# A change to a kernel

A Trainium2 kernel in raw Bass. Each change is traced through the code before it is run; then its result is given, and at the end why.

## The inputs

The reference program's inputs, by name, type and shape:

~~~text
x: float32 [16, 256, 128]
ctx_1024: float32 [16, 1601, 128]
L0_attn_Wq: float32 [128, 128]
L0_attn_bq: float32 [128]
L0_attn_Wk: float32 [128, 128]
L0_attn_bk: float32 [128]
L0_attn_Wv: float32 [128, 128]
L0_attn_bv: float32 [128]
L0_attn_Wo: float32 [128, 128]
L0_attn_bo: float32 [128]
L0_xattn_prefix_k: float32 [10, 128]
L0_xattn_prefix_v: float32 [10, 128]
L0_ffn_wg: float32 [64, 128]
L0_ffn_shared_w1: float32 [768, 128]
L0_ffn_shared_w2: float32 [128, 384]
L0_ffn_expert_w1: float32 [64, 768, 128]
L0_ffn_expert_w2: float32 [64, 128, 384]
~~~

## The kernel

This version passes the check below. Parts that the changes do not touch are left out, as marked.

~~~python
from contextlib import ExitStack
import numpy as np
import concourse.bass as bass
from concourse import mybir
F32 = mybir.dt.float32
BF16 = mybir.dt.bfloat16
I32 = mybir.dt.int32
ALU = mybir.AluOpType
ACT = mybir.ActivationFunctionType
AX = mybir.AxisListType
P = 128
BATCHES, SEQ, DIM = 16, 256, 128
TOKENS = BATCHES * SEQ
TILES = TOKENS // P
CTX, PREFIX = 1601, 10
KEYS = CTX + PREFIX
KCH = -(-KEYS // P)
KLAST = KEYS - (KCH - 1) * P
CLAST = CTX - (KCH - 1) * P
EXPERTS, TOPK, CAP, FFN = 64, 8, 160, 384
FCH = FFN // P
SLOTS = EXPERTS * CAP
HALF = CAP // 2
SPARE = CAP
ZROWS = 76
ROW = DIM + EXPERTS + 1
EPS = 1e-5
STEP = 4
RING = 8
BANK = 512
CHOSEN = 16384
FLOAT_EPS = float(np.finfo(np.float32).eps)
FAR = 1.0e6
EW = 2 * FFN + FCH * DIM
C_ID, C_MASK, C_TRI, C_BASE = 0, P, 2 * P, 3 * P
C_COS = C_BASE + EXPERTS
C_SIN = C_COS + 2 * SEQ
C_END = C_SIN + 2 * SEQ
def constants():
# ... lines 40 to 44 left out
    for w, scale in enumerate((np.float32(DIM) ** -0.5, 1.0)):
# ... lines 46 to 50 left out
    return c
def wait(eng, sem, value):
    if isinstance(value, int) and value <= 0:
        return
    eng.wait_ge(sem, value)
def wait_apart(eng, met, sem, value):
    if isinstance(value, int):
        return wait(eng, sem, value)
    value = eng.to_reg(value)
    eng.wait_ge(met, 1)
    eng.wait_ge(sem, value)
class Chain:
    def __init__(self, eng, sem, item, per):
        self.eng, self.sem, self.base, self.per, self.n = eng, sem, item * per, per, 0
    def __call__(self, instruction, met=None):
        instruction.then_inc(self.sem, 1)
        self.n += 1
        self.need(self.n, met)
    def mark(self, instruction):
        instruction.then_inc(self.sem, 1)
        self.n += 1
        return self.n
    def need(self, n, met=None):
        if met is not None:
            wait_apart(self.eng, met, self.sem, self.base + n)
        else:
            self.eng.wait_ge(self.sem, self.base + n)
    def end(self):
        assert self.n == self.per, (self.n, self.per)
def decoder_layer(nc, x, ctxT, ctxN, preT, preV, wqkvo, bcol, bo, wgT, sw, ew, cst, out):
    slots = nc.dram_tensor("slots", [SLOTS, ROW], F32, kind="Internal").ap()
    acc1 = nc.dram_tensor("acc1", [TOKENS + SPARE, DIM], F32, kind="Internal").ap()
    es = ExitStack()
    with es:
        def sb(name, shape, dt=F32):
            return es.enter_context(nc.sbuf_tensor(name, shape, dt))
        def sem(name):
            return es.enter_context(nc.semaphore(name))
        X = sb("X", [P, TILES, DIM])
        x3T = sb("x3T", [P, TOKENS])
        C = sb("C", [P, C_END])
        ident = C[:, C_ID:C_ID + P]
        W = sb("W", [P, 6, DIM])
        bias = sb("bias", [P, 5])
        bo_all = sb("bo_all", [P, DIM])
        WG = sb("WG", [P, EXPERTS])
        SW = sb("SW", [P, EW])
        mhalf = sb("mhalf", [P, 2 * STEP])
        tri = sb("tri", [P, P], BF16)
        ones = sb("ones", [P, P], BF16)
        chosen = sb("chosen", [P, P], BF16)
        maskb = sb("maskb", [P, P], BF16)
        identb = sb("identb", [P, P], BF16)
        st1 = sb("st1", [P, 4, 6])
        mv1 = sb("mv1", [P, 4, 2])
        rs1 = sb("rs1", [P, 4])
        vv1 = sb("vv1", [P, 4])
        bv_all = sb("bv_all", [P, P])
        xn = sb("xn", [P, 4, DIM])
        xnT = sb("xnT", [P, 2, SEQ])
        rc = sb("rc", [P, 2, 2 * SEQ])
        rsn = sb("rsn", [P, 2, 2 * SEQ])
        qk = sb("qk", [P, 2, 2 * SEQ])
        v1 = sb("v1", [P, STEP, SEQ])
        pr = sb("pr", [P, 2, 3 * P])
        nm1 = sb("nm1", [P, 2, 2])
        sm1 = sb("sm1", [P, STEP, 2])
# ... lines 118 to 120 left out
        KT = sb("KT", [P, 2, KEYS])
        V = sb("V", [P, 2, KCH, DIM])
# ... lines 123 to 152 left out
        before = sb("before", [P, 2, EXPERTS], BF16)
# ... lines 154 to 161 left out
        o3 = pe2f[:, FCH * BANK:FCH * BANK + 2 * BANK].rearrange("p (a n c) -> p a n c", a=2, n=4)
        g3 = pTf[:, 0:2 * FCH * BANK].rearrange("p (a j c) -> p a j c", a=2, j=FCH)
        EWT = sb("EWT", [P, STEP, EW])
# ... lines 165 to 167 left out
        xeT = sb("xeT", [P, 2, CAP])
        sil4 = sb("sil4", [P, 2, FCH * CAP])
        g4 = sb("g4", [P, 2, FCH * CAP])
        yT = sb("yT", [P, 2, CAP])
        yr = sb("yr", [HALF, STEP, 2, DIM])
        ps = es.enter_context(nc.psum_tensor("ps", [P, 8, BANK], F32))
        s_x0 = sem("s_x0")
        s_x1 = sem("s_x1")
        s_attn = sem("s_attn")
        s_ffn = sem("s_ffn")
        s_bvw = sem("s_bvw")
        s_kvfix = sem("s_kvfix")
        s_blank = sem("s_blank")
        s_tok0 = sem("s_tok0")
        s_fill = sem("s_fill")
        s_ready = sem("s_ready")
        s_poolc = sem("s_poolc")
        a_x = sem("a_x")
        a_stats = sem("a_stats")
        a_rstd = sem("a_rstd")
        a_xn = sem("a_xn")
        a_xnTp = sem("a_xnTp")
        a_xnT = sem("a_xnT")
        a_qkp = sem("a_qkp")
        a_vp = sem("a_vp")
        a_rope = sem("a_rope")
        a_qk = sem("a_qk")
        a_v = sem("a_v")
        a_sc = sem("a_sc")
# ... lines 197 to 202 left out
        a_oT = sem("a_oT")
        a_outp = sem("a_outp")
        a_x1 = sem("a_x1")
# ... lines 206 to 227 left out
        b_x3T = sem("b_x3T")
        b_lg = sem("b_lg")
        b_lmax = sem("b_lmax")
        b_lexp = sem("b_lexp")
        b_mask = sem("b_mask")
        b_rank = sem("b_rank")
        b_rkd = sem("b_rkd")
# ... lines 235 to 239 left out
        d_gate = sem("d_gate")
        d_up = sem("d_up")
        d_sil = sem("d_sil")
        d_g = sem("d_g")
        d_y = sem("d_y")
        d_o = sem("d_o")
        d_st = [sem("d_st0"), sem("d_st1")]
# ... lines 247 to 257 left out
        e_y = sem("e_y")
        e_add = [sem("e_add0"), sem("e_add1")]
        f_add = sem("f_add")
        def tile_of(t):
            return X[:, bass.ds(t, 1), :].rearrange("p a c -> p (a c)")
        block = es.enter_context(nc.Block())
        @block.sync
        def _(sp):
            xt = x.rearrange("(n p) c -> p n c", p=P)
            first = 2 * STEP
            sp.dma_start(X[:, 0:first, :], xt[:, 0:first, :]).then_inc(s_x0, 16)
            sp.dma_start(C[:, :], cst).then_inc(s_attn, 16)
            sp.dma_start(W[:, :, :], wqkvo).then_inc(s_attn, 16)
            sp.dma_start(bias[:, :], bcol).then_inc(s_attn, 16)
            sp.dma_start(bo_all[:, :], bo.to_broadcast([P, DIM])).then_inc(s_attn, 16)
            sp.dma_start(X[:, first:TILES, :], xt[:, first:TILES, :]).then_inc(s_x1, 16)
            sp.dma_start(WG[:, :], wgT).then_inc(s_ffn, 16)
            sp.dma_start(SW[:, :], sw).then_inc(s_ffn, 16)
            for p in range(2):
                sp.dma_start(KT[:, p, CTX:KEYS], preT).then_inc(s_kvfix, 16)
                sp.dma_start(V[CLAST:KLAST, p, KCH - 1, :], preV).then_inc(s_kvfix, 16)
            def load_ctx(b, p, after):
                if after:
                    sp.wait_ge(b_sc, 4 * (b - 1))
                sp.dma_start(KT[:, p, 0:CTX], ctxT[b]).then_inc(k_in[p], 16)
                if after:
                    sp.wait_ge(b_pv, 2 * (b - 1))
                whole = (KCH - 1) * P
                src = ctxN[b]
                sp.dma_start(V[:, p, 0:KCH - 1, :], src[0:whole, :].rearrange("(n p) c -> p n c", p=P))\
                    .then_inc(v_in[p], 16)
                sp.dma_start(V[0:CLAST, p, KCH - 1, :], src[whole:CTX, :]).then_inc(v_in[p], 16)
# ... lines 290 to 292 left out
            for h in range(2):
                sp.dma_start(slots.rearrange("(n h p) c -> h p n c", h=2, p=HALF)[h],
                             blank[:, h, :].unsqueeze(1).to_broadcast([HALF, EXPERTS, ROW])).then_inc(s_fill, 16)
            rest = (TOKENS + SPARE) // ZROWS
            sp.dma_start(acc1.rearrange("(n p) c -> p n c", p=ZROWS),
# ... lines 298 to 300 left out
            with sp.Fori(1, BATCHES // 2) as k:
                for p in range(2):
                    load_ctx(2 * k + p, p, True)
            def load_expert(e, i, after):
                if after:
                    sp.wait_ge(e_yTp, e - STEP + 1)
                sp.dma_start(EWT[:, i, :], ew[e]).then_inc(w_in[i], 16)
            def load_rows(e, i):
                sp.dma_start(er[:, i, :, :], slots[bass.ds(e * CAP, CAP), :].rearrange("(h p) c -> p h c", h=2))\
                    .then_inc(r_in[i], 16)
            for i in range(STEP):
                load_expert(i, i, False)
            ov = out[0:TOKENS, :].rearrange("(n p) c -> p n c", p=P)
            with sp.Fori(0, TOKENS // BANK // 2) as k:
                for p in range(2):
                    sp.wait_ge(d_o, 2 * k + p + 1)
                    sp.dma_start(ov[:, bass.ds(8 * k + 4 * p, 4), :], o3[:, p, :, :]).then_inc(d_st[p], 16)
            for i in range(RING):
                sp.wait_ge(b_scat[i], 16 * (TOPK * TILES // RING + 1))
            for i in range(STEP):
                load_rows(i, i)
            with sp.Fori(1, EXPERTS // STEP) as k:
                for i in range(STEP):
                    load_expert(k * STEP + i, i, True)
                    sp.wait_ge(e_xTp, (k - 1) * STEP + i + 1)
                    sp.wait_ge(e_row, (k - 1) * STEP + i + 1)
                    load_rows(k * STEP + i, i)
        @block.gpsimd
        def _(pool):
            last_slot, last_row = pool.to_reg(SLOTS - 1), pool.to_reg(TOKENS + SPARE - 1)
            pool.memset(ones[:, :], 1.0)
            pool.memset(mhalf[:, :], -0.5).then_inc(a_norm2, 1)
            pool.memset(before[:, :, :], 0.0).then_inc(s_poolc, 1)
            pool.memset(blank[:, :, :], 0.0).then_inc(s_poolc, 1)
            pool.wait_ge(s_poolc, 2)
            pool.iota(blank[:, :, ROW - 1:ROW].bitcast(I32), pattern=[[HALF, 2], [0, 1]], base=TOKENS,
                      channel_multiplier=1).then_inc(s_blank, 1)
            pool.iota(tok0[:, :], pattern=[[P, RING]], base=-P * RING, channel_multiplier=1).then_inc(s_tok0, 1)
            pool.wait_ge(s_tok0, 1)
            for i in range(RING):
                pool.dma_start(rows[:, i, ROW - 1:ROW].bitcast(I32), tok0[:, i:i + 1]).then_inc(b_scat[i], 16)
            def period(b, r, k, lo, hi):
                if lo <= -2:
                    n = 2 * (r % 2)
                    pool.wait_ge(a_stats, b + 3)
                    pool.tensor_tensor(rs1[:, n:n + 2], vv1[:, n:n + 2], mhalf[:, 0:2], ALU.pow).then_inc(a_rstd, 1)
                if lo <= -1 <= hi:
                    if isinstance(b, int) and b == -1:
                        pool.wait_ge(s_bvw, 3)
                    pool.wait_ge(a_xn, b + 2)
                    xb = X[:, bass.ds(2 * (b + 1), 2), :]
                    pool.tensor_tensor(xb, xb, bo_all[:, :].unsqueeze(1).to_broadcast([P, 2, DIM]), ALU.add)\
                        .then_inc(a_x, 1)
                if lo <= 0 <= hi:
                    pool.wait_ge(a_rope, 2 * b + 2)
                    wait(pool, a_sc, b - 1)
                    pool.tensor_tensor(qk[:, r % 2, :], rc[:, r % 2, :], rsn[:, r % 2, :], ALU.add).then_inc(a_qk, 1)
                if r == STEP - 1 and lo <= 4 <= hi:
                    wait_apart(pool, s_blank, a_stats2, b - 3)
                    pool.tensor_scalar(ms2[:, :], mv2[:, :, 0], -1.0, None, ALU.mult).then_inc(a_neg2, 1)
                    rs = rs2[:, bass.ds(2 * (b - 7), 2 * STEP)]
                    pool.tensor_tensor(rs, vv2[:, :], mhalf[:, :], ALU.pow).then_inc(a_rstd2, 1)
                    pool.wait_ge(a_neg2, k)
                    pool.wait_ge(a_rstd2, k)
                    pool.tensor_tensor(nm2[:, bass.ds(2 * (b - 7), 2 * STEP)], ms2[:, :], rs, ALU.mult)\
                        .then_inc(a_norm2, 1)
            periods(pool, period, BATCHES, 2, 4)
            def scatter(t, r, ks):
                wait_apart(pool, s_blank, b_idx, t + 1)
                for k in ks:
                    pool.indirect_dma_start(slots, bass.IndirectOffsetOnAxis(ap=idx[:, r, k:k + 1], axis=0),
                                            rows[:, r, :], None, bounds_check=last_slot, oob_is_err=False)\
                        .then_inc(b_scat[r], 16)
            def period(t, r, floor, lo, hi):
                if lo <= 4 <= hi:
                    scatter(t - 4, (r - 4) % RING, range(TOPK))
            pool.wait_ge(s_fill, 64)
            tiles(pool, period)
            def add(e, i, k):
                if not (isinstance(e, int) and e < 2):
                    pool.wait_ge(e_add[i % 2], 32 * (2 * k + i // 2))
                wait_apart(pool, s_blank, e_y, e + 1)
                for h in range(2):
                    acc = out if i % 2 == 0 else acc1
                    pool.indirect_dma_start(
                        acc, bass.IndirectOffsetOnAxis(ap=tok4[:, i, h:h + 1].bitcast(I32), axis=0),
                        yr[:, i, h, :], None, bounds_check=last_row, oob_is_err=True,
                        compute_op=ALU.add).then_inc(e_add[i % 2], 16)
            for p in range(2):
                pool.wait_ge(d_st[p], 16 * (TOKENS // BANK // 2))
            for i in range(STEP):
                add(i, i, 0)
# ... lines 393 to 395 left out
            for p in range(2):
                pool.wait_ge(e_add[p], 32 * (EXPERTS // 2))
            pool.dma_start(out[0:TOKENS, :].rearrange("(p r) c -> p (r c)", p=P),
                           acc1[0:TOKENS, :].rearrange("(p r) c -> p (r c)", p=P),
# ... lines 400 to 402 left out
        def _(pe):
            pe.wait_ge(s_attn, 4 * 16)
            mm, tr = pe.matmul, pe.transpose
            pe.wait_ge(s_bvw, 1)
            mm(ps[:, 6, 0:DIM], bv_all[:, :], W[:, 5, :], start=True, stop=True).then_inc(s_bvw, 1)
            pe.wait_ge(s_ready, 1)
            def period(b, r, k, lo, hi):
                p, o = r % 2, 1 - r % 2
                if isinstance(b, int) and b == 0:
                    pe.wait_ge(s_bvw, 3)
                if lo <= 0 <= hi:
                    pe.wait_ge(a_xnT, b + 1)
                    wait(pe, a_rope, 2 * b)
                    for w in range(2):
                        for i in range(2):
                            last = mm(ps[:, w, i * SEQ:(i + 1) * SEQ], W[:, 2 * w + i, :], xnT[:, p, :],
                                      start=True, stop=True)
                        last.then_inc(a_qkp, 1)
                    wait(pe, a_v, b)
                    for i in range(2):
                        last = mm(ps[:, 2, i * P:(i + 1) * P], xnT[:, p, i * P:(i + 1) * P], W[:, 4, :],
                                  start=True, stop=True)
                    last.then_inc(a_vp, 1)
                if lo <= -1 <= hi:
                    pe.wait_ge(a_xn, b + 2)
                    wait(pe, a_xnT, b + 1)
                    for i in range(2):
                        last = tr(ps[:, 7, i * P:(i + 1) * P], xn[:, 2 * o + i, :], ident)
                    last.then_inc(a_xnTp, 1)
                if lo <= 1 <= hi:
                    pe.wait_ge(a_qk, b)
                    wait(pe, a_exp, b - 1)
                    for q0, c0, width in ((0, 0, P), (P, P, SEQ)):
                        mm(ps[:, 3, c0:c0 + width], qk[:, o, q0:q0 + P], qk[:, o, SEQ:SEQ + width],
                           start=True, stop=False)
                        last = mm(ps[:, 3, c0 + q0:c0 + q0 + P], identb[:, :], maskb[:, :], start=False, stop=True)
                    last.then_inc(a_sc, 1)
                if lo <= 2 <= hi:
                    pe.wait_ge(a_exp, b - 1)
                    wait(pe, a_prT, b - 2)
                    for i in range(3):
                        last = tr(ps[:, 4, i * P:(i + 1) * P], pr[:, p, i * P:(i + 1) * P], ident)
                    last.then_inc(a_prTp, 1)
                if lo <= 3 <= hi:
                    pe.wait_ge(a_prT, b - 2)
                    pe.wait_ge(a_v, b - 2)
                    wait(pe, a_oT, b - 3)
                    v = v1[:, (r + 1) % STEP, :]
                    mm(ps[:, 5, 0:SEQ], v[:, 0:P], prT[:, o, 0:SEQ], start=True, stop=False)
                    mm(ps[:, 5, P:SEQ], v[:, P:SEQ], prT[:, o, SEQ:3 * P], start=False, stop=True).then_inc(a_oTp, 1)
                if lo <= 4 <= hi:
                    pe.wait_ge(a_oT, b - 3)
                    if isinstance(b, int):
                        wait(pe, a_x1, b - 4)
                    for i in range(2):
                        last = mm(ps[:, 6, i * P:(i + 1) * P], oT[:, p, i * P:(i + 1) * P], W[:, 5, :],
                                  start=True, stop=True)
                    last.then_inc(a_outp, 1)
            periods(pe, period, BATCHES, 2, 4)
            def period(t, r, floor, lo, hi):
                if isinstance(t, int) and t == 1:
                    pe.wait_ge(a_x1, BATCHES)
                p, o = r % 2, 1 - r % 2
                batch = (r // 2) % 2
                before_batch = ((r - 1) // 2) % 2
                def scores(half):
                    for i in range(2 * half, 2 * half + 2):
                        c0, c1 = i * BANK, min(KEYS, (i + 1) * BANK)
                        last = mm(ps[:, i, 0:c1 - c0], q2T[:, p, :], KT[:, batch, c0:c1], start=True, stop=True)
                    last.then_inc(b_sc, 1)
                def transposed(gr):
                    wait(pe, b_exp, t)
                    if gr == 1:
                        wait(pe, b_pTd, t - 1)
                    if gr == 2:
                        wait(pe, b_pTa, t)
                    if gr == 3:
                        wait(pe, b_pTb, t)
                    for n in range(4 * gr, min(KCH, 4 * gr + 4)):
                        w = P if n < KCH - 1 else KLAST
                        last = tr(ps[0:w, 4 + gr % 2, (n % 4) * P:(n % 4 + 1) * P], pe2[:, o, n * P:n * P + w], ident)
                    last.then_inc(b_pTp, 1)
                def values(n0, n1):
                    for n in range(n0, n1):
                        w = P if n < KCH - 1 else KLAST
                        last = mm(ps[:, 6, 0:DIM], pT[0:w, o, n * P:(n + 1) * P], V[0:w, before_batch, n, :],
                                  start=(n == 0), stop=(n == KCH - 1))
                    return last
                if lo <= 4 <= hi:
                    wait(pe, b_mask, t - 3)
                    wait(pe, b_lexp, t - 3)
                    mm(ps[:, 7, 0:EXPERTS], tri[:, :], mask[:, p, :], start=True, stop=False)
                    mm(ps[:, 7, 0:EXPERTS], chosen[:, :], mask[:, p, :], start=False, stop=False)
                    mm(ps[:, 7, 0:EXPERTS], ones[:, :], before[:, p, :], start=False, stop=True).then_inc(b_rank, 1)
                if lo <= 0 <= hi:
                    wait(pe, b_q2T, t + 1)
# ... lines 499 to 502 left out
                if lo <= 3 <= hi:
                    wait(pe, b_x3n, t - 2)
                    wait(pe, b_rkd, t - 3)
                    tr(ps[:, 7, 0:P], rows[:, (r - 3) % RING, 0:DIM], ident).then_inc(b_x3Tp, 1)
                if lo <= 1 <= hi:
                    transposed(0)
                    transposed(1)
                if lo <= 3 <= hi:
                    wait(pe, b_x3T, t - 2)
                    mm(ps[:, 7, 0:EXPERTS], x3s[:, o, :], WG[:, :], start=True, stop=True).then_inc(b_lg, 1)
                if lo <= 0 <= hi:
                    scores(1)
# ... lines 515 to 531 left out
                    values(8, KCH).then_inc(b_pv, 1)
            for used in (a_v, a_exp, a_prT):
                pe.wait_ge(used, BATCHES)
            pe.wait_ge(a_rope, 2 * BATCHES)
            pe.wait_ge(s_kvfix, 64)
            pe.wait_ge(s_ffn, 2 * 16)
            pe.wait_ge(s_poolc, 2)
            pe.wait_ge(s_ready, 2)
            tiles(pe, period)
            def up3(c, p):
                for j in range(FCH):
                    if not (isinstance(c, int) and c == 0):
                        pe.wait_ge(d_g, 3 * c - FCH + j + 1)
                    for bank, f, s in ((3 + j, FFN + j * P, d_gate), (j, j * P, d_up)):
                        mm(ps[:, bank, :], SW[:, f:f + P], x3T[:, bass.ds(c * BANK, BANK)],
                           start=True, stop=True).then_inc(s, 1)
            def down3(c, p):
                pe.wait_ge(d_g, 3 * c + 3)
                if not (isinstance(c, int) and c < 2):
                    pe.wait_ge(d_o, c - 1)
                for i in range(4):
                    for j in range(FCH):
                        last = mm(ps[:, 6 + p, i * P:(i + 1) * P], g3[:, p, j, i * P:(i + 1) * P],
                                  SW[:, 2 * FFN + j * DIM:2 * FFN + (j + 1) * DIM],
                                  start=(j == 0), stop=(j == FCH - 1))
                last.then_inc(d_y, 1)
            pe.wait_ge(b_x3T, TILES)
            pe.wait_ge(b_lexp, TILES)
            pe.wait_ge(b_rkd, TILES)
            up3(0, 0)
            up3(1, 1)
            down3(0, 0)
            def two3(k):
                for p in range(2):
                    up3(2 * k + p, p)
                    down3(2 * k + p - 1, 1 - p)
            two3(1)
            with pe.Fori(2, TOKENS // BANK // 2) as k:
                two3(k)
            down3(TOKENS // BANK - 1, 1)
            def step(e, i, k, lo, hi):
                p = i % 2
                if lo <= 0 <= hi:
                    pe.wait_ge(e_xT, e + 1)
                    pe.wait_ge(w_in[i], 16 * (k + 1))
                    if not (isinstance(e, int) and e < 2):
                        pe.wait_ge(e_g, e - 1)
                    for f0, bank in ((FFN, 3), (0, 1)):
                        for j in range(FCH):
                            last = mm(ps[:, bank + p, j * CAP:(j + 1) * CAP], EWT[:, i, f0 + j * P:f0 + (j + 1) * P],
                                      xeT[:, p, :], start=True, stop=True)
                        last.then_inc(e_h, 1)
                if lo <= -1 <= hi:
                    i1 = (i + 1) % STEP
                    pe.wait_ge(r_in[i1], 16 * (k + 1 + (i + 1) // STEP))
                    if not (isinstance(e, int) and e < 0):
                        pe.wait_ge(e_xT, e + 1)
                    for h in range(2):
                        last = tr(ps[:, 0, h * HALF:(h + 1) * HALF], er[:, i1, h, 0:DIM], ident[0:HALF, 0:HALF])
                    last.then_inc(e_xTp, 1)
                if lo <= 1 <= hi:
                    pe.wait_ge(e_g, e)
                    if not (isinstance(e, int) and e < 2):
                        pe.wait_ge(e_yT, e - 1)
                    w = EWT[:, (i - 1) % STEP, 2 * FFN:]
                    for j in range(FCH):
                        last = mm(ps[:, 5, 0:CAP], w[:, j * DIM:(j + 1) * DIM], g4[:, 1 - p, j * CAP:(j + 1) * CAP],
                                  start=(j == 0), stop=(j == FCH - 1))
                    last.then_inc(e_yTp, 1)
                if lo <= 2 <= hi:
                    pe.wait_ge(e_yT, e - 1)
                    if not (isinstance(e, int) and e < 3):
                        pe.wait_ge(e_y, e - 2)
                    for h in range(2):
                        last = tr(ps[0:HALF, 6, h * P:(h + 1) * P], yT[:, p, h * HALF:(h + 1) * HALF], ident)
                    last.then_inc(e_yp, 1)
            pe.wait_ge(d_o, TOKENS // BANK)
            periods(pe, step, EXPERTS, 1, 2)
        @block.scalar
        def _(act):
            def period(b, r, k, lo, hi):
                p, o = r % 2, 1 - r % 2
                if lo <= 0 <= hi:
                    act.wait_ge(a_vp, b + 1)
                    act.activation(v1[:, r, :], ps[:, 2, 0:SEQ], ACT.Copy).then_inc(a_v, 1)
                if lo <= -1 <= hi:
                    act.wait_ge(a_xnTp, b + 2)
                    act.activation(xnT[:, o, :], ps[:, 7, 0:SEQ], ACT.Copy).then_inc(a_xnT, 1)
                if lo <= 2 <= hi:
                    act.wait_ge(a_prTp, b - 1)
                    act.activation(prT[:, p, :], ps[:, 4, 0:3 * P], ACT.Copy).then_inc(a_prT, 1)
                if lo <= 1 <= hi:
                    act.wait_ge(a_max, b)
                    for i, (c0, c1) in enumerate(((0, P), (P, 3 * P))):
                        last = act.activation(pr[:, o, c0:c1], ps[:, 3, c0:c1], ACT.Exp, bias=nm1[:, o, i:i + 1],
                                              accum_out=sm1[:, (r - 1) % STEP, i:i + 1])
                    last.then_inc(a_exp, 1)
                if lo <= 3 <= hi:
                    act.wait_ge(a_oTp, b - 2)
                    act.activation(oT[:, o, :], ps[:, 5, 0:SEQ], ACT.Copy).then_inc(a_oT, 1)
            periods(act, period, BATCHES, 2, 4)
            def period(t, r, floor, lo, hi):
                p, o = r % 2, 1 - r % 2
                if isinstance(t, int) and t in (-1, 3):
                    act.wait_ge(a_norm2, 2 if t < 0 else BATCHES // STEP + 1)
                if lo <= -1 <= hi:
                    wait(act, b_q2Tp, t)
                    act.activation(q2n[:, o, :], tile_of(t + 1), ACT.Identity, bias=nm2[:, bass.ds(t + 1, 1)],
                                   scale=rs2[:, bass.ds(t + 1, 1)]).then_inc(b_q2n, 1)
                if lo <= 3 <= hi:
                    wait(act, b_x3Tp, t - 2)
                    act.activation(x3s[:, o, :], ps[:, 7, 0:P], ACT.Copy)
                    act.activation(x3T[:, bass.ds((t - 3) * P, P)], ps[:, 7, 0:P], ACT.Copy).then_inc(b_x3T, 1)
                def taken(gr, s):
                    wait(act, b_pTp, 4 * (t - 1) + gr + 1)
                    wait(act, b_pv, t - 2)
                    act.activation(pT[:, o, gr * BANK:(gr + 1) * BANK], ps[:, 4 + gr % 2, :], ACT.Copy).then_inc(s, 1)
                if lo <= 1 <= hi:
                    taken(0, b_pTa)
                    taken(1, b_pTb)
                if lo <= 3 <= hi:
                    wait(act, b_lmax, t - 2)
                    act.activation(gt[:, o, :], ps[:, 7, 0:EXPERTS], ACT.Exp, bias=nlm[:, o:o + 1],
                                   accum_out=gsum[:, o:o + 1]).then_inc(b_lexp, 1)
                if lo <= 1 <= hi:
                    taken(2, b_pTc)
                if lo <= 0 <= hi:
                    wait(act, b_max, t + 1)
                    wait(act, b_pTp, 4 * (t - 1))
                    act.activation(pe2[:, p, :], ps[:, 0:4, :].rearrange("p a b -> p (a b)")[:, 0:KEYS], ACT.Exp,
                                   bias=nmx[:, p:p + 1], accum_out=sm2[:, r % 4:r % 4 + 1]).then_inc(b_exp, 1)
                if lo <= -1 <= hi:
                    wait(act, b_q2Tp, t + 2)
                    act.activation(q2T[:, o, :], ps[:, 4, 0:P], ACT.Copy).then_inc(b_q2T, 1)
            tiles(act, period)
            def silu3(c):
                for j in range(FCH):
                    act.wait_ge(d_gate, 3 * c + j + 1)
                    if not (isinstance(c, int) and c == 0):
                        act.wait_ge(d_g, 3 * c - FCH + j + 1)
                    act.activation(sil3[:, j, :], ps[:, 3 + j, :], ACT.Silu).then_inc(d_sil, 1)
            silu3(0)
            with act.Fori(1, TOKENS // BANK) as c:
                silu3(c)
            def step(e, i, k, lo, hi):
                p = i % 2
                if lo <= 0 <= hi:
                    act.wait_ge(e_h, 2 * e + 1)
                    act.activation(sil4[:, p, :], ps[:, 3 + p, 0:FCH * CAP], ACT.Silu).then_inc(e_sil, 1)
                if lo <= -1 <= hi:
                    act.wait_ge(e_xTp, e + 2)
                    act.activation(xeT[:, 1 - p, :], ps[:, 0, 0:CAP], ACT.Copy).then_inc(e_xT, 1)
                if lo <= 1 <= hi:
                    act.wait_ge(e_yTp, e)
                    if not (isinstance(e, int) and e < 3):
                        act.wait_ge(e_yp, e - 2)
                    act.activation(yT[:, 1 - p, :], ps[:, 5, 0:CAP], ACT.Copy).then_inc(e_yT, 1)
            periods(act, step, EXPERTS, 1, 2)
        @block.vector
        def _(dve):
            def period(b, r, k, lo, hi):
                p, o = r % 2, 1 - r % 2
                ln1, ln2 = Chain(dve, a_c1, b + 2, 2), Chain(dve, a_c2, b - 4, 2)
                if isinstance(b, int) and b == 0:
                    dve.tensor_copy(tri[:, :], C[:, C_TRI:C_TRI + P])
                    dve.tensor_scalar(chosen[:, :], ident, float(CHOSEN), None, ALU.mult).then_inc(s_ready, 1)
                if lo <= -1 <= hi:
                    dve.wait_ge(a_rstd, b + 2)
                    wait(dve, a_xnTp, b)
                    for i in range(2):
                        n = 2 * o + i
                        last = dve.tensor_scalar(xn[:, n, :], tile_of(2 * (b + 1) + i), mv1[:, n, 0:1],
                                                 rs1[:, n:n + 1], ALU.subtract, ALU.mult)
                    last.then_inc(a_xn, 1)
                if lo <= -2:
                    if isinstance(b, int) and b == STEP - 2:
                        dve.wait_ge(s_x1, 16)
                    for i in range(2):
                        last = dve.bn_stats(st1[:, 2 * p + i, :], tile_of(2 * (b + 2) + i))
                    n_st1 = ln1.mark(last)
                def rotated(w):
                    cols = slice(w * SEQ, (w + 1) * SEQ)
                    dve.wait_ge(a_qkp, 2 * b + w + 1)
                    if w == 0:
                        wait(dve, a_qk, b - 1)
                    for i, (dst, tab) in enumerate(((rc, C_COS), (rsn, C_SIN))):
                        last = dve.scalar_tensor_tensor(dst[:, p, cols], ps[:, w, i * SEQ:(i + 1) * SEQ],
                                                        bias[:, 2 * w + i:2 * w + i + 1],
                                                        C[:, tab + w * SEQ:tab + (w + 1) * SEQ], ALU.add, ALU.mult)
                    last.then_inc(a_rope, 1)
                if lo <= 0 <= hi:
                    rotated(0)
                if lo <= -2:
                    ln1.need(n_st1, s_x0)
                    for i in range(2):
                        last = dve.bn_aggr(mv1[:, 2 * p + i, :], st1[:, 2 * p + i, :])
                    n_mv1 = ln1.mark(last)
                if lo <= 0 <= hi:
                    rotated(1)
                if lo <= -2:
                    ln1.need(n_mv1)
                    dve.tensor_scalar(vv1[:, 2 * p:2 * p + 2], mv1[:, 2 * p:2 * p + 2, 1], EPS, None, ALU.add)\
                        .then_inc(a_stats, 1)
                if isinstance(b, int) and b == -2:
                    dve.wait_ge(s_attn, 4 * 16)
                    dve.tensor_copy(bv_all[:, :], bias[:, 4:5].to_broadcast([P, P])).then_inc(s_bvw, 1)
                    dve.tensor_copy(maskb[:, :], C[:, C_MASK:C_MASK + P])
                    dve.tensor_copy(identb[:, :], ident).then_inc(s_ready, 1)
                    dve.wait_ge(s_bvw, 2)
                    dve.tensor_tensor(bo_all[:, :], bo_all[:, :], ps[:, 6, 0:DIM], ALU.add).then_inc(s_bvw, 1)
                if lo <= 1 <= hi:
# ... lines 743 to 772 left out
            periods(dve, period, BATCHES, 2, 4)
            def period(t, r, floor, lo, hi):
                p, o = r % 2, 1 - r % 2
                now, last, prev, third, fourth = (lo <= lag <= hi for lag in range(5))
# ... lines 777 to 781 left out
                def newton_a():
                    x3.need(x3.n)
                    x3.mark(dve.scalar_tensor_tensor(a, y, vh, y, ALU.mult, ALU.mult))
                def newton_y():
                    x3.need(x3.n)
                    x3.mark(dve.scalar_tensor_tensor(y, a, 1.5, y, ALU.add, ALU.mult))
                if fourth:
                    wait(dve, b_rank, t - 3)
                    dve.tensor_scalar(over[:, :], ps[:, 7, 0:EXPERTS], float(CHOSEN + CAP), FAR, ALU.is_ge, ALU.mult)
                    dve.tensor_tensor(slot[:, :], ps[:, 7, 0:EXPERTS], C[:, C_BASE:C_BASE + EXPERTS], ALU.add)\
                        .then_inc(b_rkd, 1)
                if prev:
                    wait(dve, b_pv, t - 1)
                    dve.scalar_tensor_tensor(tile_of(t - 2), ps[:, 6, 0:DIM], ri2[:, p:p + 1], tile_of(t - 2),
                                             ALU.mult, ALU.add).then_inc(b_x2, 1)
                if fourth:
                    wait(dve, b_rkd, t - 3)
                    sl.mark(dve.tensor_tensor(slot[:, :], slot[:, :], over[:, :], ALU.add))
                if prev:
# ... lines 801 to 808 left out
                if fourth:
                    sl.need(sl.n)
                    dve.tensor_scalar(idx[:, row4, :], slot8[:, :], -1.0 - CHOSEN, None, ALU.add).then_inc(b_idx, 1)
                if prev:
                    x3.need(x3.n)
# ... lines 814 to 840 left out
                if third:
                    wait_apart(dve, s_ready, b_lexp, t - 2)
                    n_top = rt.mark(dve.max(top[:, o, :], gt[:, o, :]))
                if prev:
# ... lines 845 to 856 left out
                if now:
                    mc.need(n_max)
                    dve.tensor_reduce(nmx[:, p:p + 1], mx[:, p, 0:2], AX.X, ALU.max, negate=True).then_inc(b_max, 1)
                if last:
                    wait(dve, b_pv, t - 2)
                    wait(dve, b_pTp, 4 * (t - 1) + 4)
                    dve.tensor_copy(pT[0:KLAST, o, 3 * BANK:3 * BANK + P], ps[0:KLAST, 5, 0:P]).then_inc(b_pTd, 1)
                if prev:
                    x3.need(x3.n)
                    dve.tensor_scalar(rows[:, row2, 0:DIM], tile_of(t - 2), mv3[:, p, 0:1], y,
                                      ALU.subtract, ALU.mult).then_inc(b_x3n, 1)
                if third:
                    rt.need(n_mask)
# ... lines 870 to 881 left out
            def mul3(c, p):
                for j in range(FCH):
                    dve.wait_ge(d_sil, 3 * c + j + 1)
                    dve.wait_ge(d_up, 3 * c + j + 1)
                    if not (isinstance(c, int) and c < 2):
                        dve.wait_ge(d_y, c - 1)
                    dve.tensor_tensor(g3[:, p, j, :], sil3[:, j, :], ps[:, j, :], ALU.mult).then_inc(d_g, 1)
            def sum3(c, p):
                dve.wait_ge(d_y, c + 1)
                if not (isinstance(c, int) and c < 2):
                    dve.wait_ge(d_st[p], 16 * (c // 2))
                dve.tensor_tensor(o3[:, p, :, :].rearrange("p a c -> p (a c)"), ps[:, 6 + p, :],
                                  X[:, bass.ds(4 * c, 4), :].rearrange("p a c -> p (a c)"), ALU.add).then_inc(d_o, 1)
            mul3(0, 0)
            mul3(1, 1)
            sum3(0, 0)
            def two3(k):
                for p in range(2):
                    mul3(2 * k + p, p)
                    c = 2 * k + p - 1
                    dve.wait_ge(d_y, c + 1)
                    wait(dve, d_st[1 - p], 16 * (k - 1 + p))
                    dve.tensor_tensor(o3[:, 1 - p, :, :].rearrange("p a c -> p (a c)"), ps[:, 7 - p, :],
                                      X[:, bass.ds(4 * c, 4), :].rearrange("p a c -> p (a c)"), ALU.add)\
                        .then_inc(d_o, 1)
            two3(1)
            with dve.Fori(2, TOKENS // BANK // 2) as k:
                two3(k)
            sum3(TOKENS // BANK - 1, 1)
            def step(e, i, k, lo, hi):
                p = i % 2
                if lo <= 0 <= hi:
                    dve.wait_ge(e_sil, e + 1)
                    dve.wait_ge(e_h, 2 * e + 2)
                    if not (isinstance(e, int) and e < 2):
                        dve.wait_ge(e_yTp, e - 1)
                    dve.tensor_tensor(g4[:, p, :], sil4[:, p, :], ps[:, 1 + p, 0:FCH * CAP], ALU.mult).then_inc(e_g, 1)
                if lo <= 2 <= hi:
                    i2 = (i + 2) % STEP
                    dve.wait_ge(e_yp, e - 1)
                    dve.wait_ge(e_row, e - 1)
                    gate = gate4[:, i2, :].unsqueeze(2).to_broadcast([HALF, 2, DIM])
                    dve.tensor_tensor(yr[:, i2, :, :], ps[0:HALF, 6, 0:2 * DIM].rearrange("p (h c) -> p h c", h=2),
                                      gate, ALU.mult).then_inc(e_y, 1)
                if lo <= 0 <= hi:
                    if not (isinstance(e, int) and e < STEP):
                        dve.wait_ge(e_add[p], 32 * (2 * k + i // 2 - 1))
                    dve.wait_ge(r_in[i], 16 * (k + 1))
                    dve.tensor_copy(tok4[:, i, :], er[:, i, :, ROW - 1])
                    dve.tensor_copy(gate4[:, i, :], er[:, i, :, bass.ds(e + DIM, 1)].rearrange("p h a -> p (h a)"))\
                        .then_inc(e_row, 1)
            periods(dve, step, EXPERTS, 1, 2)
def periods(eng, period, items, ahead, behind):
    def bounds(t):
        return max(-ahead, t - items + 1), min(t, behind)
    for t in range(-ahead, STEP):
        period(t, t % STEP, t // STEP, *bounds(t))
    with eng.Fori(1, items // STEP - 1) as k:
        for r in range(STEP):
            period(k * STEP + r, r, k, -ahead, behind)
    for t in range(items - STEP, items + behind):
        period(t, t % STEP, t // STEP, *bounds(t))
def tiles(eng, period):
    def peeled(t):
        period(t, t % RING, lambda lag, n: (t - lag) // n, max(-1, t - TILES + 1), min(t, 4))
    start, turns = 4, (TILES - 5) // RING
    for t in range(-1, start):
        peeled(t)
    with eng.Fori(0, turns) as k:
        for i in range(RING):
            period(k * RING + start + i, (start + i) % RING,
                   lambda lag, n, i=i: k * (RING // n) + (start + i - lag) // n, -1, 4)
    for t in range(start + turns * RING, TILES + 4):
        peeled(t)
def kernel(x, ctx_1024, L0_attn_Wq, L0_attn_bq, L0_attn_Wk, L0_attn_bk, L0_attn_Wv, L0_attn_bv, L0_attn_Wo,
# ... lines 957 to 960 left out
    def lay(a):
        return np.ascontiguousarray(a)
    def packed(w1, w2):
        lead = w1.shape[:-2]
        a = np.swapaxes(w1, -1, -2)
        b = np.swapaxes(w2, -1, -2).reshape(*lead, FCH, P, DIM)
        b = np.moveaxis(b, -3, -2).reshape(*lead, P, FCH * DIM)
        return lay(np.concatenate([a, b], axis=-1))
# ... lines 969 to 987 left out
    args = [nc.dram_tensor(n, a.shape, mybir.dt.from_np(a.dtype), kind="ExternalInput").ap() for n, a in arrays.items()]
    out = nc.dram_tensor("out", [TOKENS + SPARE, DIM], F32, kind="ExternalOutput").ap()
# ... lines 990 to 993 left out
~~~

## The check

Each version is built for the chip and then run in the instruction-level simulator with its race detector on. The run must end, and the outputs must be finite and agree with the reference within bounds. A version can fail by a data race, a semaphore race, a deadlock, NaN or inf, wrong values, a read of memory that it has not written, or a refusal by the build. The simulator fills memory that was never written with NaN and refuses most reads of bytes that still belong to an earlier tile. The race detector takes semaphore waits and drains, with what follows from them, as order. Queue order serves between TensorE's matmuls and transposes, except in the row-tile case below; on another engine it does not order a compute instruction's write after an earlier compute instruction's read, whatever the distance. It also counts as data races, when nothing orders them, two engines on one PSUM bank and 32-partition quadrant, reads included; two matmuls from different row tiles of one tiling mode into one bank and quadrant; and two Pool instructions in which different Q7 cores both read or both write the same 16 partitions, the cores being counted from each operand's start partition. A wait on an engine's compute instruction covers its earlier compute instructions. Most reads of SBUF or PSUM bytes last written under another tensor's name are refused, padding included.

## Change 1, to the kernel above

~~~diff
--- before.py
+++ after.py
@@ -105,6 +105,8 @@
         mv1 = sb("mv1", [P, 4, 2])
         rs1 = sb("rs1", [P, 4])
         vv1 = sb("vv1", [P, 4])
+        ng1 = sb("ng1", [P, 4])
+        mr1 = sb("mr1", [P, 4])
         bv_all = sb("bv_all", [P, P])
         xn = sb("xn", [P, 4, DIM])
         xnT = sb("xnT", [P, 2, SEQ])
@@ -174,6 +176,7 @@
         s_x0 = sem("s_x0")
         s_x1 = sem("s_x1")
         s_attn = sem("s_attn")
+        s_rot = sem("s_rot")
         s_ffn = sem("s_ffn")
         s_bvw = sem("s_bvw")
         s_kvfix = sem("s_kvfix")
@@ -184,6 +187,7 @@
         s_poolc = sem("s_poolc")
         a_x = sem("a_x")
         a_stats = sem("a_stats")
+        a_pow = sem("a_pow")
         a_rstd = sem("a_rstd")
         a_xn = sem("a_xn")
         a_xnTp = sem("a_xnTp")
@@ -264,12 +268,13 @@
         @block.sync
         def _(sp):
             xt = x.rearrange("(n p) c -> p n c", p=P)
-            first = 2 * STEP
+            first = 4
             sp.dma_start(X[:, 0:first, :], xt[:, 0:first, :]).then_inc(s_x0, 16)
-            sp.dma_start(C[:, :], cst).then_inc(s_attn, 16)
+            sp.dma_start(C[:, 0:C_COS], cst[:, 0:C_COS]).then_inc(s_attn, 16)
             sp.dma_start(W[:, :, :], wqkvo).then_inc(s_attn, 16)
             sp.dma_start(bias[:, :], bcol).then_inc(s_attn, 16)
             sp.dma_start(bo_all[:, :], bo.to_broadcast([P, DIM])).then_inc(s_attn, 16)
+            sp.dma_start(C[:, C_COS:C_END], cst[:, C_COS:C_END]).then_inc(s_rot, 16)
             sp.dma_start(X[:, first:TILES, :], xt[:, first:TILES, :]).then_inc(s_x1, 16)
             sp.dma_start(WG[:, :], wgT).then_inc(s_ffn, 16)
             sp.dma_start(SW[:, :], sw).then_inc(s_ffn, 16)
@@ -311,14 +316,19 @@
             for i in range(STEP):
                 load_expert(i, i, False)
             ov = out[0:TOKENS, :].rearrange("(n p) c -> p n c", p=P)
-            with sp.Fori(0, TOKENS // BANK // 2) as k:
+            def store(c, p):
+                sp.wait_ge(d_o, c + 1)
+                sp.dma_start(ov[:, bass.ds(4 * c, 4), :], o3[:, p, :, :]).then_inc(d_st[p], 16)
+            chunks = TOKENS // BANK
+            with sp.Fori(0, chunks // 2 - 1) as k:
                 for p in range(2):
-                    sp.wait_ge(d_o, 2 * k + p + 1)
-                    sp.dma_start(ov[:, bass.ds(8 * k + 4 * p, 4), :], o3[:, p, :, :]).then_inc(d_st[p], 16)
+                    store(2 * k + p, p)
             for i in range(RING):
                 sp.wait_ge(b_scat[i], 16 * (TOPK * TILES // RING + 1))
             for i in range(STEP):
                 load_rows(i, i)
+            for p in range(2):
+                store(chunks - 2 + p, p)
             with sp.Fori(1, EXPERTS // STEP) as k:
                 for i in range(STEP):
                     load_expert(k * STEP + i, i, True)
@@ -343,7 +353,9 @@
                 if lo <= -2:
                     n = 2 * (r % 2)
                     pool.wait_ge(a_stats, b + 3)
-                    pool.tensor_tensor(rs1[:, n:n + 2], vv1[:, n:n + 2], mhalf[:, 0:2], ALU.pow).then_inc(a_rstd, 1)
+                    pool.tensor_tensor(rs1[:, n:n + 2], vv1[:, n:n + 2], mhalf[:, 0:2], ALU.pow).then_inc(a_pow, 1)
+                    pool.wait_ge(a_pow, b + 3)
+                    pool.tensor_tensor(mr1[:, n:n + 2], ng1[:, n:n + 2], rs1[:, n:n + 2], ALU.mult).then_inc(a_rstd, 1)
                 if lo <= -1 <= hi:
                     if isinstance(b, int) and b == -1:
                         pool.wait_ge(s_bvw, 3)
@@ -454,12 +466,22 @@
                     pe.wait_ge(a_oT, b - 3)
                     if isinstance(b, int):
                         wait(pe, a_x1, b - 4)
+                    else:
+                        pe.wait_ge(a_stats, b + 3)
                     for i in range(2):
                         last = mm(ps[:, 6, i * P:(i + 1) * P], oT[:, p, i * P:(i + 1) * P], W[:, 5, :],
                                   start=True, stop=True)
                     last.then_inc(a_outp, 1)
             periods(pe, period, BATCHES, 2, 4)
+            def up3(c, j):
+                if not (isinstance(c, int) and c == 0):
+                    pe.wait_ge(d_g, 3 * c - FCH + j + 1)
+                for bank, f, s in ((3 + j, FFN + j * P, d_gate), (j, j * P, d_up)):
+                    mm(ps[:, bank, :], SW[:, f:f + P], x3T[:, bass.ds(c * BANK, BANK)],
+                       start=True, stop=True).then_inc(s, 1)
             def period(t, r, floor, lo, hi):
+                if isinstance(t, int) and t > TILES:
+                    up3(0, t - TILES - 1)
                 if isinstance(t, int) and t == 1:
                     pe.wait_ge(a_x1, BATCHES)
                 p, o = r % 2, 1 - r % 2
@@ -538,13 +560,6 @@
             pe.wait_ge(s_poolc, 2)
             pe.wait_ge(s_ready, 2)
             tiles(pe, period)
-            def up3(c, p):
-                for j in range(FCH):
-                    if not (isinstance(c, int) and c == 0):
-                        pe.wait_ge(d_g, 3 * c - FCH + j + 1)
-                    for bank, f, s in ((3 + j, FFN + j * P, d_gate), (j, j * P, d_up)):
-                        mm(ps[:, bank, :], SW[:, f:f + P], x3T[:, bass.ds(c * BANK, BANK)],
-                           start=True, stop=True).then_inc(s, 1)
             def down3(c, p):
                 pe.wait_ge(d_g, 3 * c + 3)
                 if not (isinstance(c, int) and c < 2):
@@ -555,20 +570,6 @@
                                   SW[:, 2 * FFN + j * DIM:2 * FFN + (j + 1) * DIM],
                                   start=(j == 0), stop=(j == FCH - 1))
                 last.then_inc(d_y, 1)
-            pe.wait_ge(b_x3T, TILES)
-            pe.wait_ge(b_lexp, TILES)
-            pe.wait_ge(b_rkd, TILES)
-            up3(0, 0)
-            up3(1, 1)
-            down3(0, 0)
-            def two3(k):
-                for p in range(2):
-                    up3(2 * k + p, p)
-                    down3(2 * k + p - 1, 1 - p)
-            two3(1)
-            with pe.Fori(2, TOKENS // BANK // 2) as k:
-                two3(k)
-            down3(TOKENS // BANK - 1, 1)
             def step(e, i, k, lo, hi):
                 p = i % 2
                 if lo <= 0 <= hi:
@@ -598,6 +599,8 @@
                         last = mm(ps[:, 5, 0:CAP], w[:, j * DIM:(j + 1) * DIM], g4[:, 1 - p, j * CAP:(j + 1) * CAP],
                                   start=(j == 0), stop=(j == FCH - 1))
                     last.then_inc(e_yTp, 1)
+                if isinstance(e, int) and e == 2:
+                    pe.wait_ge(d_o, TOKENS // BANK)
                 if lo <= 2 <= hi:
                     pe.wait_ge(e_yT, e - 1)
                     if not (isinstance(e, int) and e < 3):
@@ -605,12 +608,37 @@
                     for h in range(2):
                         last = tr(ps[0:HALF, 6, h * P:(h + 1) * P], yT[:, p, h * HALF:(h + 1) * HALF], ident)
                     last.then_inc(e_yp, 1)
-            pe.wait_ge(d_o, TOKENS // BANK)
-            periods(pe, step, EXPERTS, 1, 2)
+            pe.wait_ge(b_x3T, TILES)
+            pe.wait_ge(b_lexp, TILES)
+            pe.wait_ge(b_rkd, TILES)
+            def ups(c):
+                for j in range(FCH):
+                    up3(c, j)
+            def two3(k):
+                for p in range(2):
+                    ups(2 * k + p)
+                    down3(2 * k + p - 1, 1 - p)
+            ups(1)
+            down3(0, 0)
+            two3(1)
+            with pe.Fori(2, TOKENS // BANK // 2) as k:
+                two3(k)
+            pe.wait_ge(d_g, FCH * (TOKENS // BANK - 1) + 1)
+            step(-1, STEP - 1, -1, -1, -1)
+            down3(TOKENS // BANK - 1, 1)
+            periods(pe, step, EXPERTS, 1, 2, first=0)
         @block.scalar
         def _(act):
             def period(b, r, k, lo, hi):
                 p, o = r % 2, 1 - r % 2
+                if lo <= -1 <= hi:
+                    act.wait_ge(a_rstd, b + 2)
+                    wait(act, a_xnTp, b)
+                    for i in range(2):
+                        n = 2 * o + i
+                        last = act.activation(xn[:, n, :], tile_of(2 * (b + 1) + i), ACT.Identity,
+                                              bias=mr1[:, n:n + 1], scale=rs1[:, n:n + 1])
+                    last.then_inc(a_xn, 1)
                 if lo <= 0 <= hi:
                     act.wait_ge(a_vp, b + 1)
                     act.activation(v1[:, r, :], ps[:, 2, 0:SEQ], ACT.Copy).then_inc(a_v, 1)
@@ -695,16 +723,8 @@
                 if isinstance(b, int) and b == 0:
                     dve.tensor_copy(tri[:, :], C[:, C_TRI:C_TRI + P])
                     dve.tensor_scalar(chosen[:, :], ident, float(CHOSEN), None, ALU.mult).then_inc(s_ready, 1)
-                if lo <= -1 <= hi:
-                    dve.wait_ge(a_rstd, b + 2)
-                    wait(dve, a_xnTp, b)
-                    for i in range(2):
-                        n = 2 * o + i
-                        last = dve.tensor_scalar(xn[:, n, :], tile_of(2 * (b + 1) + i), mv1[:, n, 0:1],
-                                                 rs1[:, n:n + 1], ALU.subtract, ALU.mult)
-                    last.then_inc(a_xn, 1)
                 if lo <= -2:
-                    if isinstance(b, int) and b == STEP - 2:
+                    if isinstance(b, int) and b == 0:
                         dve.wait_ge(s_x1, 16)
                     for i in range(2):
                         last = dve.bn_stats(st1[:, 2 * p + i, :], tile_of(2 * (b + 2) + i))
@@ -719,6 +739,8 @@
                                                         bias[:, 2 * w + i:2 * w + i + 1],
                                                         C[:, tab + w * SEQ:tab + (w + 1) * SEQ], ALU.add, ALU.mult)
                     last.then_inc(a_rope, 1)
+                if isinstance(b, int) and b == 0:
+                    dve.wait_ge(s_rot, 16)
                 if lo <= 0 <= hi:
                     rotated(0)
                 if lo <= -2:
@@ -730,6 +752,8 @@
                     rotated(1)
                 if lo <= -2:
                     ln1.need(n_mv1)
+                    wait(dve, a_rstd, b + 1)
+                    dve.tensor_scalar(ng1[:, 2 * p:2 * p + 2], mv1[:, 2 * p:2 * p + 2, 0], -1.0, None, ALU.mult)
                     dve.tensor_scalar(vv1[:, 2 * p:2 * p + 2], mv1[:, 2 * p:2 * p + 2, 1], EPS, None, ALU.add)\
                         .then_inc(a_stats, 1)
                 if isinstance(b, int) and b == -2:
@@ -931,10 +955,10 @@
                     dve.tensor_copy(gate4[:, i, :], er[:, i, :, bass.ds(e + DIM, 1)].rearrange("p h a -> p (h a)"))\
                         .then_inc(e_row, 1)
             periods(dve, step, EXPERTS, 1, 2)
-def periods(eng, period, items, ahead, behind):
+def periods(eng, period, items, ahead, behind, first=None):
     def bounds(t):
         return max(-ahead, t - items + 1), min(t, behind)
-    for t in range(-ahead, STEP):
+    for t in range(-ahead if first is None else first, STEP):
         period(t, t % STEP, t // STEP, *bounds(t))
     with eng.Fori(1, items // STEP - 1) as k:
         for r in range(STEP):
~~~

### Trace

1. Hunks in order.
 - `ng1`, `mr1` `[P, 4]` fp32 are added: 32 bytes per partition.
 - Semaphores `s_rot` and `a_pow` are added.
 - SP: the first X load shrinks to 4 tiles. C is split at `C_COS`, with the tail on `s_rot`.
 - SP: stores 6 and 7 move behind `load_rows(0..3)`.
 - Pool: pow increments `a_pow`; a new multiply writes `mr1` and increments `a_rstd`.
 - PE: loop lag 4 gains a wait on `a_stats`. `up3(0, j)` moves into tile periods 33 to 35. `step(-1)` runs before `down3(7)`. The `d_o` wait moves to e == 2, before bank 6.
 - ACT takes over the writing of `xn`; DVE loses it, along with its waits on `a_rstd` and `a_xnTp`.
 - DVE: `s_x1` wait at b == 0, `s_rot` wait, `a_rstd` wait, write of `ng1`.
 - `periods` gains `first`.

2. Loads. Four tiles are batches 0 and 1, whose `bn_stats` run at b = -2 and -1. Batch 2 is read at b = 0, after `dve.wait_ge(s_x1, 16)`. No printed numeric-trip line waits on `s_x0`: `ln1.need(n_st1, s_x0)` drops `met` for ints. That part is unaltered and belongs to the version stated to pass, so nothing new hangs on it. `s_attn` still gets four DMAs, 64 in all. Columns 0 to `C_COS` hold ident, mask, tri and base. cos/sin are read only in `rotated`, first at b = 0, behind `s_rot` 16.

3. Who writes `ng1`, `rs1`, `mr1` before the reads? At b = -2 DVE writes `ng1[0:2]`, then `vv1` with `a_stats` to 1. Pool waits for 1, pow raises `a_pow` to 1, it waits `b + 3` = 1, and the multiply raises `a_rstd` to 1. ACT at b = -1 waits `b + 2` = 1. At b = 5: `a_stats` 8, `a_pow` 8, `a_rstd` 8. The last, b = 13, gives 16. All are Pool SBUF operands on 128 partitions from 0, so the Q7 cores align, and the read of pow's result has its own wait. ACT computes x*rstd - mean*rstd, the same value.

4. Write after read on those slots. DVE at b overwrites the slot of item b in `ng1` and `vv1`; `wait(dve, a_rstd, b + 1)` means the multiply of item b is complete. Pool overwrites `rs1` and `mr1` of item b, which ACT read. Pool's period b-1 already met `pool.wait_ge(a_xn, b + 2)` with value b+1, item b. That closes it.

5. Removing DVE's `a_rstd >= b + 2`: does `bn_aggr` at b now overwrite `mv1` unordered after the `tensor_scalar` reads of item b? DVE queue order does not serve. Before it, `rotated(0)` waits `a_qkp` for 2b+1. That matmul needed `a_xnT` b+1, hence `a_xn`, `a_rstd` and `a_stats` of item b. At b = 0 this holds with `a_qkp` 1; before b = 0 slots are fresh. For `st1`, `ln1.need(n_mv1)` waited on the earlier aggregation. Ordered.

6. `xn` on ACT: item b+1 overwrites item b-1, with `a_xnTp >= b` meaning item b-1 is transposed. Pool's in-place bias add on X follows `a_xn`, which follows ACT's read and, through `a_stats`, the `bn_stats` read.

7. PE bank 6 in the loop. DVE reads it for item b-5 in period b-1. Formerly `a_xn` came from DVE in period b and covered that; now it comes from ACT. The new `pe.wait_ge(a_stats, b + 3)` is incremented by DVE in period b, after period b-1. Can it hang? That increment needs `a_qkp` of item b, issued in PE's lag 0 before lag 4, and `a_rstd` b+1, raised in Pool's period b-2. No cycle. Peeled trips keep `a_x1`.

8. Could ACT's early wait close a cycle? ACT at b needs Pool period b-1's first action, so Pool period b-2 must finish. Its `a_rope` 2b-2 comes from DVE period b-2, and at r = 3 its `a_stats2` needs PE and ACT work of periods up to b-2. Every edge points back. DVE's lines 743 to 772 are left out. The next-group `mv2` writes could not have rested on the removed `a_rstd` wait, since Pool raises the count for item b+2 before reading `mv2` in its period b.

9. Early `up3`. `tiles` peels t = 28 to 35; t = 33, 34, 35 write banks (3,0), (4,1), (5,2). Banks 0 to 3 held scores of tile 31. PE at t = 32 waited `b_exp` 32, and ACT's exp itself waited `b_max`. Banks 4 and 5 held transposes issued at t = 32, copied out by ACT and DVE. `values(8, KCH)` at t = 32 consumes those copies, but its waits sit in lines 515 to 531, left out. Correct use of `pT` there needs both groups 2 and 3 copied. From t = 33, lo is 2, and printed lag 3 and 4 work uses bank 7 only. `SW` was waited with `s_ffn`; x3T columns 0:512 with `b_x3T`.

10. Can DVE or ACT clobber SBUF still in use? `g3` overlays pT, read by PE at t = 32; `d_up` is raised at t = 33 or later, so it covers that, and `d_sil` covers ACT's writes. ACT and DVE start the dense part only after their own tiles. `sil3`'s allocation is left out; PE's `pe2` reads end at t = 32 too. Banks 6 and 7 are first taken by `down3`, after `b_rkd` 32, which DVE raises in period 35, past its bank 6 read.

11. Dense chunks. `ups(1)` j = 0 waits `d_g` 1, with the shared waits kept before it. Chunks number 8; SP's loop has 3 trips storing 0 to 5. DVE for c = 6 waits `d_st[0]` 48, stores 0, 2, 4; c = 7 waits `d_st[1]` 48, stores 1, 3, 5. Stores 6 and 7 are not needed for either, so their move cannot stall DVE. Pool still waits 64 on both.

12. `step(-1, 3, -1, -1, -1)`: i1 = 0, `r_in[0]` >= 16*(−1+1+1) = 16. SP reaches `load_rows(0)` after `d_o` 6 and the scatters; `down3(5)` is already issued by PE. Bank 0's last reader is chunk 7 j = 0, the 22nd `d_g`; the wait is 3*7+1 = 22. Then `down3(7)` takes bank 7 after `d_g` 24. `er`'s allocation is left out, and no printed view overlays it.

13. Expert steps from 0, with `e_xTp` raised once for e = -1. Banks 1 and 2: DVE's reads ended by `d_g` 24. Banks 3, 4, 5: ACT's silu reads precede `e_xT` 1, waited in lag 0. Bank 6 is first written at e = 2, behind `d_o` 8. e == 2 is peeled, so the test fires.

14. Weighing. The removed DVE waits were the main danger, and `mv1` is closed by `a_qkp` in `rotated(0)`, bank 6 by the new `a_stats` wait. The riskiest new access is `up3(0, j)` into banks 4 and 5, resting on the copies that `values` consumes, partly unseen. No printed line leads to a fault; the forecast is that it passes.

Verdict before the run: it passes the check (chance of passing: 86 in 100).

### Result

The version passed the check.

## Why change 1 passed

A near version failed with a data race:

~~~text
PsumBankConflict: PSUM bank conflict (core 0): PE WRITE(ps) and the earlier DVE READ(ps) both use PSUM bank 6, partitions 0-31, and nothing orders them: the earlier instruction is DVE instruction #81 and engine PE is only synchronized with DVE instructions through #78.
[cut]
~~~

From that version to this one:

~~~diff
--- before.py
+++ after.py
@@ -467,4 +467,6 @@
                     if isinstance(b, int):
                         wait(pe, a_x1, b - 4)
+                    else:
+                        pe.wait_ge(a_stats, b + 3)
                     for i in range(2):
                         last = mm(ps[:, 6, i * P:(i + 1) * P], oT[:, p, i * P:(i + 1) * P], W[:, 5, :],
~~~

The weak place is PSUM bank 6 in the attention loop. PE writes `ps[:, 6, ...]` for item b-4 in period b, while DVE has just read the bank for item b-5, by the `a_x1` counting in its period b-1 (DVE's own lines there are left out). Peeled trips are held by `wait(pe, a_x1, b - 4)`; the loop had none.

In the kernel before the change the cover was indirect. DVE itself raised `a_xn` at the top of its period b, and PE waited `a_xn` at b + 2. With `xn` made on ACT, that wait reaches DVE through `a_rstd` and `a_stats` b + 2, and through ACT's earlier waits such as `a_max` b-1. The `a_stats` increment is raised in DVE's period b-1, and what PE reaches there is likely ahead of the bank 6 read.

The new `pe.wait_ge(a_stats, b + 3)` names the increment of DVE's period b, which follows the read. The near version lacks exactly this `else` branch, and its message fits: PE was synchronized through DVE #78, the reader was #81. That #81 is the read of item b-5 is likely, since the message names no period.

The rule is the checker's, in the message: two engines on one bank and quadrant need an order. The Trainium skill's PSUM page says the same collision is a hardware error on the chip.

The trace in hindsight. The forecast was right. Step 7 decided it: `a_xn` now comes from ACT, and `pe.wait_ge(a_stats, b + 3)` restores the order.

Step 8's remark on `mv2` holds. The removed wait at DVE period b was for b + 2, raised in Pool's period b-1 ahead of that period's `mv2` read. By the `a_stats2` and `Chain` counting, the writes that follow Pool's read at b = 7 begin in DVE's period 8, where the wait for 10 did not cover the read. The wait for 11 at b = 9 did, but only after the first of those writes, so another wait has to order them.

Steps 7, 8, 9, 10 and 12 rested partly on left-out lines: DVE's bank 6 read, the `mv2` writes, the waits around `values`, and the `sil3` and `er` allocations. The pass settles these under the checker only.

To carry over. When a producer moves from one engine to another, list every PSUM bank whose reuse was ordered only through that producer's semaphore, and recount in the loop trips, apart from the peeled ones, which instruction of the old engine the consumer's waits still reach.
